# A change to a kernel

A Trainium2 kernel in raw Bass. Each change is traced through the code before it is run; then its result is given, and at the end why.

## The inputs

From the reference program:

~~~python
kernel_name = 'mk_lm_tower_d1_tok_ids512_r4_60e75c'
~~~

The reference program's inputs, by name, type and shape:

~~~text
x: int32 [32, 128]
L0_tok_token_emb: float32 [128, 128]
L0_tok_time_lin_w: float32 [64]
L0_tok_time_lin_b: float32 [64]
L0_tok_time_w: float32 [64]
L0_tok_time_b: float32 [64]
L0_tok_vel_w1: float32 [64]
L0_tok_vel_b1: float32 [64]
L0_tok_vel_w2: float32 [128, 64]
L0_tok_vel_b2: float32 [128]
L0_tok_vel_ln_g: float32 [128]
L0_tok_vel_ln_b: float32 [128]
L0_tok_dur_lin_w: float32 [64]
L0_tok_dur_lin_b: float32 [64]
L0_tok_dur_w: float32 [64]
L0_tok_dur_b: float32 [64]
L0_attn_W_qkv: float32 [128, 384]
L0_attn_b_qkv: float32 [384]
L0_attn_W_proj: float32 [128, 128]
L0_attn_b_proj: float32 [128]
L0_ffn_Ws: float32 [128, 8]
L0_ffn_bs: float32 [8]
L0_ffn_W1: float32 [8, 128, 512]
L0_ffn_b1: float32 [8, 512]
L0_ffn_W2: float32 [8, 512, 128]
L0_ffn_b2: float32 [8, 128]
~~~

## The kernel

This version passes the check below. Parts that the changes do not touch are left out, as marked.

~~~python
from contextlib import ExitStack
import concourse.bass as bass
import numpy as np
from concourse import mybir
ALU = mybir.AluOpType
ACT = mybir.ActivationFunctionType
AX = mybir.AxisListType
F32 = mybir.dt.float32
I32 = mybir.dt.int32
U32 = mybir.dt.uint32
BF16 = mybir.dt.bfloat16
P = 128
D = 128
H = 8
DH = D // H
HALF = D // 2
E = 8
F = 512
FC = F // P
TOKENS = 32 * 128
CAT, TIME0, NOTE0, VEL0, DUR0, VOCAB = 128, 128, 378, 410, 418, 668
TIME_STEPS = DUR_STEPS = 250
VEL_BINS = 32
ROWS = VOCAB + 1
TILES = -(-ROWS // P)
LAST = ROWS - (TILES - 1) * P
# ... lines 27 to 31 left out
SCALE = DH ** -0.5
BLOCKS = (ROWS - E) // P + E
# ... lines 34 to 42 stand in the diff
TWO_PI_BELOW = 6.283185
ROUND = 1.5 * 2.0 ** 23
PHASE_ROWS = 7
DATA_ROWS = 4
def vocabulary_rows():
    v = np.arange(TILES * P)
    rows = np.zeros((PHASE_ROWS, TILES * P), np.float32)
    time = (v >= TIME0) & (v < NOTE0)
    note = (v >= NOTE0) & (v < VEL0)
    dur = (v >= DUR0) & (v < VOCAB)
# ... lines 53 to 60 left out
def pitch_rows():
    i = np.arange(D // 4)
    rows = np.zeros((PHASE_ROWS - DATA_ROWS, D), np.float32)
    rows[0, 0::4] = rows[0, 1::4] = 2.0 ** -i / (2 * np.pi)
    rows[1, 2::4] = rows[1, 3::4] = (i + 1) / 12
# ... lines 66 to 74 stand in the diff
            return ctx.enter_context(nc.sbuf_tensor(name, shape, dt))
        def sem(name):
            return ctx.enter_context(nc.semaphore(name))
        tok_in = sb("tok_in", [P, DMA_JOBS], I32)
# ... lines 79 to 89 left out
        ident, upper = con[:, 0, :], con[:, 1, :]
# ... lines 91 to 96 left out
        bias3 = sb("bias3", [BIAS_ROWS, 3 * D + E], BF16)
        b_zv, b_proj, b_gate = bias3[:, 0:2 * D], bias3[:, 2 * D:3 * D], bias3[:, 3 * D:]
# ... lines 99 to 105 stand in the diff
        neg_half = sb("neg_half", [P, 2])
        tie_rank = sb("tie_rank", [P, E])
        expert_no = sb("expert_no", [1, E])
        block_no = sb("block_no", [1, BLOCKS])
        row_no = sb("row_no", [P, BLOCKS])
        slot_no = sb("slot_no", [P, HEAD_MM * P])
# ... lines 112 to 124 left out
        zmax = sb("zmax", [P, TILES, H, 1])
        prob = sb("prob", [P, TILES, D])
# ... lines 127 to 175 stand in the diff
        got, made = spent[:, 0:DMA_JOBS], spent[:, DMA_JOBS:JOBS]
        scratch = sb("scratch", [1, 8])
        ps = ctx.enter_context(nc.psum_tensor("ps", [P, 8, 512], F32))
        ps_lin = ps[:, 0, 0:5 * HALF].rearrange("p (t n) -> p t n", n=HALF)
        ps_sin = ps[:, 1, 0:7 * HALF].rearrange("p (t n) -> p t n", n=HALF)
        ps_vel = ps[:, 2, 0:P]
        ps_zv = [ps[:, g, :].rearrange("p (t k n) -> p t k n", t=2, k=2) for g in range(PAIRS)]
# ... lines 183 to 195 stand in the diff
                             "w2_in", "b2_in", "tok_loaded", "mm_loaded"))
        zeros_set = sem("zeros_set")
# ... lines 198 to 205 left out
        dve_seq = sem("dve_seq")
# ... lines 207 to 211 left out
        x1T_done = sem("x1T_done")
        wz_done = sem("wz_done")
# ... lines 214 to 226 stand in the diff
        exp_done = sem("exp_done")
        att_done = sem("att_done")
# ... lines 229 to 234 left out
        gate_done = sem("gate_done")
        lshift_done = sem("lshift_done")
# ... lines 237 to 242 stand in the diff
        blocks_done = sem("blocks_done")
        slack_out = sem("slack_out")
        rows_sorted = sem("rows_sorted")
        block_in = [sem(f"block_in{b}") for b in range(BLOCKS)]
        xT_ps = sem("xT_ps")
# ... lines 248 to 261 stand in the diff
        made_done = sem("made_done")
        DMA_PARTS = ((0, 6), (6, 12), (12, DMA_JOBS))
        rows_got = [sem(f"rows_got{i}") for i in range(len(DMA_PARTS))]
        out_done = sem("out_done")
        MM_BANK = 4
        MM_BANKS = -(-MM_JOBS // MM_BANK)
        ctx.enter_context(nc.allow_low_precision("sums of small whole numbers are exact"))
        def last_rows(t):
            return P if t < TILES - 1 else LAST
        block = ctx.enter_context(nc.Block())
        @block.sync
        def _(sp):
            sp.dma_start(ph_in[:, :], phases[:, :]).then_inc(phases_in, 16)
            sp.dma_start(rw[:, :], rows[:, :]).then_inc(rw_in, 16)
            sp.dma_start(h[:, 0, :], token_emb[:, :]).then_inc(emb_in, 16)
            sp.dma_start(w[:, :], weights[:, :]).then_inc(w_in, 16)
            sp.dma_start(con[:, :, :], consts[:, :, :]).then_inc(con_in, 16)
            sp.dma_start(vel_gb[:, :, :], vel_scale[:, :, :]).then_inc(scale_in, 16)
            sp.dma_start(tok_in[:, :], x_dma[:, :]).then_inc(tok_loaded, 16)
            sp.dma_start(mm_in[:, :], x_mm.broadcast_to([P, MM_TOKENS])).then_inc(mm_loaded, 16)
            sp.dma_start(w1_sb[:, :, :], w1[:, :, :]).then_inc(w1_in, 16)
# ... lines 283 to 305 stand in the diff
                             got[:, a:b, :]).then_inc(out_done, 16)
            sp.wait_ge(out_done, 16 * (len(DMA_PARTS) + MM_BANKS))
        @block.gpsimd
        def _(pool):
            seq = [0]
            def then(ins):
                seq[0] += 1
                ins.then_inc(pool_seq, 1)
                pool.wait_ge(pool_seq, seq[0])
            pool.memset(neg_half[:, :], -0.5)
            pool.memset(ones[:, :], 1.0)
# ... lines 317 to 322 stand in the diff
                      allow_small_or_imprecise_dtypes=True)
            pool.iota(slot_no[:, :], [[1, HEAD_MM * P]], base=0, channel_multiplier=0,
                      allow_small_or_imprecise_dtypes=True)
            pool.iota(row_no[:, :], [[P, BLOCKS]], base=0, channel_multiplier=1,
# ... lines 327 to 329 left out
            def inverse_root(n, at, m, r):
# ... lines 331 to 333 left out
                then(pool.tensor_scalar(ve[0:n, at, 0], m[0:n, at, 1], EPS, 0.0, ALU.add, ALU.add))
                pool.tensor_tensor(r[0:n, at, 0], ve[0:n, at, 0], neg_half[0:n, 0:k], ALU.pow).then_inc(rstd_done, 1)
            def residual(i, g):
                a = slice(2 * g, 2 * g + 2)
                pool.wait_ge(x1_done, i + 1)
                pool.tensor_tensor(hx[:, a, :], h[:, a, :], x1[:, a, :], ALU.add).then_inc(hx_done, 1)
# ... lines 340 to 343 left out
            row = rw[:, D:]
            then(pool.tensor_copy(part[:, :], row))
            then(pool.tensor_tensor(rest[:, :], row, part[:, :], ALU.subtract))
            then(pool.tensor_copy(bias3[:, :], rest[:, :]))
            pool.tensor_copy(bias3[0:1, :], part[0:1, :])
            pool.tensor_tensor(bias3[64:, :], rest[64:, :], bias3[64:, :], ALU.subtract).then_inc(bias_done, 1)
# ... lines 350 to 354 left out
            residual(1, PAIR_ORDER[1])
            residual(2, PAIR_ORDER[2])
# ... lines 357 to 382 stand in the diff
            act.wait_ge(zeros_set, 1)
            act.activation(scratch[:, 0:1], zeros[0:1, 0:1], ACT.Gelu)
            act.wait_ge(vel_loaded, 16)
            act.activation(vel_hid[0:HALF, VEL_AT:VEL_AT + N_VEL], vel_n, ACT.Gelu,
                           bias=vel_b1, scale=vel_w1).then_inc(vel_hidden, 1)
            act.activation(scratch[:, 1:2], zeros[0:1, 0:1], ACT.Sin)
# ... lines 389 to 392 left out
            act.activation(h_half[:, 2, :], ps_lin[:, 0, :], ACT.Copy)
            act.activation(h_half[:, 8:11:2, :], ps_lin[:, 3:5, :], ACT.Copy).then_inc(sines_done, 1)
            act.activation(scratch[:, 2:3], zeros[0:1, 0:1], ACT.Exp)
            def x1T_copy(i, g):
                act.wait_ge(x1T_ps, i + 1)
                act.activation(x1T[:, 2 * g:2 * g + 2, :], ps_turn[g], ACT.Copy).then_inc(x1T_done, 1)
# ... lines 399 to 402 left out
            def attT_copy(i, g):
                act.wait_ge(attT_ps, i + 1)
                act.activation(attT[:, 2 * g:2 * g + 2, :], ps_turn[g], ACT.Copy).then_inc(attT_done, 1)
            def x2T_copy(i, g):
                act.wait_ge(x2T_ps, i + 1)
                act.activation(x2T[:, 2 * g:2 * g + 2, :], ps_turn[g], ACT.Copy).then_inc(x2T_done, 1)
            for step, i in ((x1T_copy, 0), (x1T_copy, 1), (exps, 0), (x1T_copy, 2), (exps, 1), (attT_copy, 0),
                            (exps, 2), (attT_copy, 1), (attT_copy, 2), (x2T_copy, 0), (x2T_copy, 1), (x2T_copy, 2)):
                step(i, PAIR_ORDER[i])
# ... lines 412 to 431 stand in the diff
                a, b = c * MM_BANK, min(c * MM_BANK + MM_BANK, MM_JOBS)
                act.wait_ge(picked, c + 1)
                act.activation(made[:, a:b, :], ps[:, c, 0:(b - a) * D].rearrange("p (j n) -> p j n", n=D),
                               ACT.Copy).then_inc(made_done, 1)
# ... lines 436 to 438 left out
        @block.tensor
        def _(pe):
            def keep_warm(n):
                for _ in range(n):
                    pe.matmul(ps_idle, zeros[:, 0:P], zeros[:, :], start=True, stop=True)
            pe.wait_ge(zeros_set, 1)
            keep_warm(6)
            pe.wait_ge(phases_in, 16)
            pe.wait_ge(cols_scaled, 1)
            for at, t, cols in ((0, 0, slice(HALF, D)), (1, 1, slice(0, D)), (3, 2, slice(0, D)),
                                (5, 3, slice(HALF, D)), (6, 4, slice(HALF, D))):
                n = cols.stop - cols.start
                mm = pe.matmul(ps[:, 1, at * HALF:at * HALF + n], row_basis[:, t * P:(t + 1) * P],
                               sin_cols[:, cols], start=True, stop=True)
            mm.then_inc(sin_phases, 1)
            for t in range(TILES - 1):
                mm = pe.matmul(ps_lin[:, t, :], row_basis[:, t * P:(t + 1) * P], lin_cols, start=True, stop=True)
            mm.then_inc(lin_phases, 1)
# ... lines 457 to 463 left out
            def x1_turn(i, g):
# ... lines 465 to 468 left out
                for t in range(2):
                    mm = pe.transpose(ps_turn[g][:, t, :], x1[:, 2 * g + t, :], ident)
                mm.then_inc(x1T_ps, 1)
                bias = b_zv.rearrange("p (t m) -> p t m", t=1)
                pe.matmul(ps_zv[g].rearrange("p t k n -> p t (k n)"), ones_bf[0:BIAS_ROWS, :],
                          bias.broadcast_to([BIAS_ROWS, 2, 2 * D]), start=True, stop=False, skip_group_check=True)
            def scores(i, g):
# ... lines 476 to 478 left out
                for t in range(2):
                    mm = pe.matmul(ps_zv[g][:, t, :, :].rearrange("p k n -> p (k n)"), x1T[:, 2 * g + t, :],
                                   w_zv, start=False, stop=True, skip_group_check=True)
                mm.then_inc(zv_done, 1)
            def att_turn(i, g):
                keep_warm(2)
                pe.wait_ge(att_done, i + 1)
                for t in range(2):
                    mm = pe.transpose(ps_turn[g][:, t, :], att[:, 2 * g + t, :], ident)
                mm.then_inc(attT_ps, 1)
# ... lines 489 to 491 left out
            def project(i, g):
                pe.wait_ge(attT_done, i + 1)
                for t in range(2):
                    mm = pe.matmul(ps_o[g][:, t, :], attT[:, 2 * g + t, :], w_proj, start=False, stop=True,
                                   skip_group_check=True)
                mm.then_inc(o_done, 1)
            def x2_turn(i, g):
                keep_warm(2)
                pe.wait_ge(x2_done, i + 1)
                for t in range(2):
                    mm = pe.transpose(ps_turn[g][:, t, :], x2[:, 2 * g + t, :], ident)
                mm.then_inc(x2T_ps, 1)
            def gate(i, g):
                pe.wait_ge(x2T_done, i + 1)
                for t in range(2 * g, 2 * g + 2):
                    mm = pe.matmul(ps_gate[:, t, :], x2T[:, t, :], w_gate, start=False, stop=True,
                                   skip_group_check=True)
                if i == PAIRS - 1:
                    mm.then_inc(gate_done, 1)
            for step, i in ((x1_turn, 0), (x1_turn, 1), (scores, 0), (x1_turn, 2), (scores, 1), (scores, 2),
                            (att_turn, 0), (project, 0), (att_turn, 1), (project, 1), (att_turn, 2), (project, 2),
                            (x2_turn, 0), (gate, 0), (x2_turn, 1), (gate, 1), (x2_turn, 2), (gate, 2)):
                step(i, PAIR_ORDER[i])
# ... lines 515 to 569 stand in the diff
                for t in range(TILES):
                    n = last_rows(t)
                    mm = pe.matmul(ps_back[0:n, t, :], tail_pick[:, b - BACK_DMA, t * P:t * P + n], y[:, b, :],
                                   start=(b == BACK_DMA and t % 4 == 0), stop=(b == BLOCKS - 1),
# ... lines 574 to 589 stand in the diff
                        if j == 0:
                            pe.wait_ge(pick_done, t + 1)
                            pe.wait_ge(tab_done, t + 1)
                        n = last_rows(t)
                        mm = pe.matmul(ps[:, c, (j % MM_BANK) * D:(j % MM_BANK + 1) * D],
                                       pick[0:n, t, j * P:(j + 1) * P], tab[0:n, t, :],
                                       start=(t == 0), stop=(t == TILES - 1))
                mm.then_inc(picked, 1)
        @block.vector
        def _(dve):
            seq = [0]
            def then(ins):
# ... lines 602 to 607 stand in the diff
                dve.wait_ge(rstd_done, n_root[0])
            dve.memset(zeros[:, :].bitcast(U32), 0).then_inc(zeros_set, 1)
            dve.wait_ge(phases_in, 16)
            dve.tensor_scalar(sin_cols[0:DATA_ROWS, :], sin_cols[0:DATA_ROWS, :], float(1 / (2 * np.pi)), None,
                              ALU.mult).then_inc(cols_scaled, 1)
            dve.wait_ge(rw_in, 16)
            dve.tensor_tensor(rw[:, D:2 * D], rw[:, 0:D], rw[:, D:2 * D], ALU.subtract).then_inc(bz_done, 1)
            dve.wait_ge(sin_phases, 1)
            then(dve.tensor_scalar(turns[:, :, :], ps_sin, ROUND, ROUND, ALU.add, ALU.subtract))
            dve.tensor_tensor(frac[:, :, :], ps_sin, turns[:, :, :], ALU.subtract).then_inc(frac_done, 1)
# ... lines 618 to 621 left out
            def stat(src, m, g):
                for t in (2 * g, 2 * g + 1):
                    ins = dve.bn_stats(stats[:, t, :], src[:, t, :])
                then(ins)
                for t in (2 * g, 2 * g + 1):
                    ins = dve.bn_aggr(m[:, t, :], stats[:, t, :])
                ins.then_inc(var_done, 1)
            def norm(src, m, r, dst, done, g):
                root_ready()
                for t in (2 * g, 2 * g + 1):
                    ins = dve.tensor_scalar(dst[:, t, :], src[:, t, :], m[:, t, 0:1], r[:, t, :],
                                            ALU.subtract, ALU.mult)
                ins.then_inc(done, 1)
# ... lines 635 to 642 left out
            def shift(i, g):
# ... lines 644 to 647 left out
                dve.tensor_tensor(heads(zs[:, a, :]), z, wide(zmax[:, a, :, :]), ALU.subtract).then_inc(zs_done, 1)
            def weigh(i, g):
# ... lines 650 to 654 left out
                dve.tensor_tensor(heads(att[:, a, :]), heads(pv[:, a, :]), wide(zrec[:, a, :, :]),
                                  ALU.mult).then_inc(att_done, 1)
# ... lines 657 to 665 left out
            dve.tensor_tensor(w[:, D:2 * D], w[:, 0:D], w[:, D:2 * D], ALU.subtract).then_inc(wz_done, 1)
# ... lines 667 to 669 left out
            then(dve.tensor_tensor(h_half[:, 4:7:2, :], h_half[:, 4:7:2, :], ps_lin[:, 1:3, :], ALU.add))
            stat1(1, PAIR_ORDER[1])
            root_ready()
            then(dve.tensor_scalar(vn[0:n, :], ps_vel[0:n, :], mv[0:n, TILES, 0:1], rstd[0:n, TILES, :],
                                   ALU.subtract, ALU.mult))
            dve.wait_ge(scale_in, 16)
            then(dve.tensor_tensor(vn[0:n, :], vn[0:n, :], vel_gb[0:n, 0, :], ALU.mult))
            then(dve.tensor_tensor(vn[0:n, :], vn[0:n, :], vel_gb[0:n, 1, :], ALU.add))
            norm1(0, PAIR_ORDER[0])
            t = NOTES_AND_VEL
            then(dve.tensor_tensor(h[0:n, t, :], h[0:n, t, :], vn[0:n, :], ALU.add))
            stat1(2, PAIR_ORDER[2])
            norm1(1, PAIR_ORDER[1])
            dve.wait_ge(con_in, 16)
            dve.tensor_copy(upper_bf[:, :], upper).then_inc(upper_done, 1)
            dve.wait_ge(tok_loaded, 16)
            dve.tensor_scalar(tok[:, :], tok_in[:, :], float(VOCAB), 0.0, ALU.min, ALU.max).then_inc(tok_done, 1)
            for step, i in ((norm1, 2), (shift, 0), (shift, 1), (weigh, 0), (shift, 2),
                            (weigh, 1), (stat2, 0), (weigh, 2), (norm2, 0), (stat2, 1), (stat2, 2), (norm2, 1),
                            (norm2, 2)):
                step(i, PAIR_ORDER[i])
            dve.wait_ge(gate_done, 1)
            then(dve.tensor_reduce(lmax[:, :, :], ps_gate, AX.X, ALU.max))
            wide_max = lmax[:, :, :].broadcast_to([P, TILES, E])
            then(dve.tensor_tensor(best[:, :, :], ps_gate, wide_max, ALU.is_equal))
            dve.tensor_tensor(lshift[:, :, :], ps_gate, wide_max, ALU.subtract).then_inc(lshift_done, 1)
            dve.wait_ge(consts_set, 1)
# ... lines 697 to 803 stand in the diff
    from concourse.bass_utils import run_bass_kernel_spmd as _run
# ... lines 805 to 807 left out
    sines = _np.zeros((PHASE_ROWS, HALF + D), f32)
# ... lines 809 to 813 left out
    vel = _np.zeros((HALF + 1, 2 * P + 2 + N_VEL), f32)
# ... lines 815 to 844 left out
    for name in arrays:
        arrays[name] = _np.ascontiguousarray(arrays[name])
        args.append(nc.dram_tensor(name, arrays[name].shape, mybir.dt.from_np(arrays[name].dtype),
                                   kind="ExternalInput").ap())
    args.append(nc.dram_tensor("out", (TOKENS, D), F32, kind="ExternalOutput").ap())
# ... lines 850 to 852 left out
~~~

## The check

Each version is built for the chip and then run in the instruction-level simulator with its race detector on. The run must end, and the outputs must be finite and agree with the reference within bounds. A version can fail by a data race, a semaphore race, a deadlock, NaN or inf, wrong values, a read of memory that it has not written, or a refusal by the build. The simulator fills memory that was never written with NaN and refuses most reads of bytes that still belong to an earlier tile.

## Change 1, to the kernel above

~~~diff
--- before.py
+++ after.py
@@ -34,9 +34,10 @@
 HEAD_MM = 4
 TAIL_MM = 3
 BACK_DMA = BLOCKS - TAIL_MM
+WIDE = 2 * D + 1
 BIAS_ROWS = 65
 JOBS = TOKENS // P
-MM_JOBS = 14
+MM_JOBS = 13
 DMA_JOBS = JOBS - MM_JOBS
 MM_TOKENS = MM_JOBS * P
 DMA_TOKENS = DMA_JOBS * P
@@ -66,9 +67,10 @@
     rows[2, 1::2] = 1 / 4
     return rows
 def build(nc, x_dma, x_mm, phases, vel, vel_scale, consts, token_emb, weights, rows, w1, w2, b2, out):
-    x2_sorted = nc.dram_tensor("x2_sorted", [ROWS + P - 1, D], F32)
-    y_blocks = nc.dram_tensor("y_blocks", [BACK_DMA * P + 1, D], F32)
-    table = nc.dram_tensor("table", [ROWS, D], F32)
+    rows_by_expert = nc.dram_tensor("rows_by_expert", [ROWS + P - 1, WIDE], F32)
+    row_slots = nc.dram_tensor("row_slots", [ROWS, 1], U32)
+    y_blocks = nc.dram_tensor("y_blocks", [BLOCKS * P, D], F32)
+    y_early = nc.dram_tensor("y_early", [BACK_DMA * P + 1, D], F32)
     PAIR_ORDER = (0, 2, 1)
     with ExitStack() as ctx:
         def sb(name, shape, dt=F32):
@@ -99,7 +101,7 @@
         w1_sb = sb("w1_sb", [P, E, F + FC])
         w2_sb = sb("w2_sb", [P, E, FC, D])
         b2_sb = sb("b2_sb", [P, E, D])
-        zeros = sb("zeros", [P, F], BF16)
+        zeros = sb("zeros", [P, 2 * WIDE], BF16)
         ones = sb("ones", [P, P])
         ones_bf = sb("ones_bf", [P, P], BF16)
         upper_bf = sb("upper_bf", [P, P], BF16)
@@ -127,49 +129,45 @@
         zsum = sb("zsum", [P, TILES, H, 1])
         zrec = sb("zrec", [P, TILES, H, 1])
         pv = sb("pv", [P, TILES, D])
-        h2 = sb("h2", [P, TILES, D])
-        x2 = sb("x2", [P, TILES, D])
+        wide_rows = sb("wide_rows", [P, TILES, WIDE])
+        x2, h2, pmax = wide_rows[:, :, 0:D], wide_rows[:, :, D:2 * D], wide_rows[:, :, 2 * D:]
         x2T = sb("x2T", [P, TILES, P])
         lmax = sb("lmax", [P, TILES, 1])
         lshift = sb("lshift", [P, TILES, E])
         lexp = sb("lexp", [P, TILES, E])
         lsum = sb("lsum", [P, TILES, 1])
-        pmax = sb("pmax", [P, TILES, 1])
         best = sb("best", [P, TILES, E])
         omax = sb("omax", [P, TILES, 1])
         onehot = sb("onehot", [P, TILES, E], BF16)
+        less = sb("less", [P, TILES, E], BF16)
         n_rows = sb("n_rows", [P, E])
         n_blocks = sb("n_blocks", [P, E])
         nil = sb("nil", [P, E])
-        row_end = sb("row_end", [P, E])
-        block_end = sb("block_end", [P, E])
-        row_start = sb("row_start", [P, 1, E])
-        block_start = sb("block_start", [P, 1, E])
-        slot_start = sb("slot_start", [P, 1, E])
+        block_start = sb("block_start", [P, 1, E + 1])
         place = sb("place", [P, 2, TILES, E])
         source = sb("source", [P, TILES, 1], U32)
         slot = sb("slot", [P, TILES, 1])
+        slot_int = sb("slot_int", [P, TILES, 1], U32)
         slot_back = sb("slot_back", [P, TILES, 1], U32)
         head_pick = sb("head_pick", [P, TILES, HEAD_MM * P])
         diag = sb("diag", [P, TILES, P])
         slot_row = sb("slot_row", [P, ROWS])
         tail_pick = sb("tail_pick", [P, TAIL_MM, ROWS])
-        begun = sb("begun", [1, BLOCKS, E])
-        ended = sb("ended", [1, BLOCKS, E])
-        offset = sb("offset", [1, 1, E])
+        ended = sb("ended", [1, BLOCKS, E - 1])
+        skipped = sb("skipped", [1, BLOCKS, E - 1])
+        padding = sb("padding", [1, 1, E])
         sums = sb("sums", [1, 2, BLOCKS, 1])
         block_expert = sb("block_expert", [1, BLOCKS], I32)
         block_row = sb("block_row", [1, BLOCKS], I32)
-        xb = sb("xb", [P, BLOCKS - HEAD_MM, D])
-        xT_head = sb("xT_head", [P, HEAD_MM, P])
+        xb = sb("xb", [P, BLOCKS, WIDE])
         xT = sb("xT", [P, 2, P])
         w1_now = sb("w1_now", [P, 3, F + FC])
-        hid = sb("hid", [P, 2, FC, P])
         act_hid = sb("act_hid", [P, 2, FC, P])
         y = sb("y", [P, BLOCKS, D])
         y_row = sb("y_row", [P, TILES, D])
         tab = sb("tab", [P, TILES, D])
         tok = sb("tok", [P, DMA_JOBS], U32)
+        tok_slot = sb("tok_slot", [P, DMA_JOBS], U32)
         mm_tok = mm_in.bitcast(F32)
         pick = sb("pick", [P, TILES, MM_TOKENS])
         spent = attention.rearrange("p i t d -> p (i t) d")
@@ -183,13 +181,12 @@
         ps_o = [ps[:, g, 0:2 * P].rearrange("p (t n) -> p t n", n=P) for g in range(PAIRS)]
         ps_turn = [ps[:, PAIRS + g, 0:2 * P].rearrange("p (t n) -> p t n", n=P) for g in range(PAIRS)]
         ps_gate = ps[:, 6, 0:TILES * E].rearrange("p (t e) -> p t e", e=E)
-        ps_rank = ps[:, 6, 64:64 + (TILES + 1) * E].rearrange("p (t e) -> p t e", e=E)
+        ps_rank = ps[:, 6, 64:64 + 2 * (TILES + 1) * E].rearrange("p (k t e) -> p k t e", k=2, e=E)
         ps_idle = ps[:, 7, :]
         ps_xT = [ps[:, i, 0:P] for i in (0, 1)]
         ps_hid = [ps[:, i, :].rearrange("p (c n) -> p c n", n=P) for i in (2, 3)]
         ps_y = [ps[:, i, 0:P] for i in (4, 5)]
-        ps_head = ps[:, 0, :]
-        ps_slot = ps[:, 4:6, :].rearrange("p b n -> p (b n)")[:, 0:ROWS]
+        ps_slot = ps[:, 6:8, :].rearrange("p b n -> p (b n)")[:, 0:ROWS]
         ps_back = ps[:, 6:8, :].rearrange("p b n -> p (b n)").rearrange("p (t n) -> p t n", n=D)
         phases_in, vel_loaded, scale_in, con_in, emb_in, w_in, rw_in, w1_in, w2_in, b2_in, tok_loaded, mm_loaded = (
             sem(n) for n in ("phases_in", "vel_loaded", "scale_in", "con_in", "emb_in", "w_in", "rw_in", "w1_in",
@@ -214,13 +211,10 @@
         bz_done = sem("bz_done")
         bias_done = sem("bias_done")
         head_picks = sem("head_picks")
-        head_ps = sem("head_ps")
-        head_done = sem("head_done")
         diag_done = sem("diag_done")
         slot_row_ps = sem("slot_row_ps")
         tail_picks = sem("tail_picks")
         back_ps = sem("back_ps")
-        zero_row_out = sem("zero_row_out")
         hx_done = sem("hx_done")
         zv_done = sem("zv_done")
         zs_done = sem("zs_done")
@@ -237,6 +231,8 @@
         lexp_done = sem("lexp_done")
         onehot_done = sem("onehot_done")
         upper_done = sem("upper_done")
+        less_done = sem("less_done")
+        pmax_done = sem("pmax_done")
         rank_done = sem("rank_done")
         source_done = sem("source_done")
         slot_done = sem("slot_done")
@@ -248,14 +244,18 @@
         xT_done = sem("xT_done")
         w1_staged = sem("w1_staged")
         up_done = sem("up_done")
-        biased = sem("biased")
         gelu_done = sem("gelu_done")
         down_done = sem("down_done")
         y_done = sem("y_done")
+        y_read = sem("y_read")
+        zero_row_out = sem("zero_row_out")
+        early_out = sem("early_out")
         y_out = sem("y_out")
+        experts_done = sem("experts_done")
+        slots_out = sem("slots_out")
+        tok_slots = sem("tok_slots")
         y_back = [sem(f"y_back{t}") for t in range(TILES)]
         tab_done = sem("tab_done")
-        table_out = sem("table_out")
         tok_done = sem("tok_done")
         pick_done = sem("pick_done")
         picked = sem("picked")
@@ -283,23 +283,26 @@
             sp.dma_start(w2_sb[:, :, :, :], w2[:, :, :, :]).then_inc(w2_in, 16)
             sp.dma_start(b2_sb[:, :, :], b2.broadcast_to([P, E, D])).then_inc(b2_in, 16)
             sp.wait_ge(zeros_set, 1)
-            zero_rows = zeros[:, 0:2 * D].bitcast(F32)
-            sp.dma_start(x2_sorted.ap()[ROWS:, :], zero_rows[0:P - 1, :]).then_inc(slack_out, 16)
-            sp.dma_start(y_blocks.ap()[BACK_DMA * P:, :], zero_rows[0:1, :]).then_inc(zero_row_out, 16)
+            zero_rows = zeros.bitcast(F32)
+            sp.dma_start(rows_by_expert.ap()[ROWS:, :], zero_rows[0:P - 1, :]).then_inc(slack_out, 16)
+            sp.dma_start(y_early.ap()[BACK_DMA * P:, :], zero_rows[0:1, 0:D]).then_inc(zero_row_out, 16)
+            sp.wait_ge(slot_done, 1)
+            full = (TILES - 1) * P
+            sp.dma_start(row_slots.ap()[0:full, :].rearrange("(t p) n -> p t n", p=P),
+                         slot_int[:, 0:TILES - 1, :]).then_inc(slots_out, 16)
+            sp.dma_start(row_slots.ap()[full:, :], slot_int[0:LAST, TILES - 1, :]).then_inc(slots_out, 16)
             sp.wait_ge(blocks_done, 1)
             sp.wait_ge(slack_out, 16)
             sp.wait_ge(rows_sorted, TILES * 16)
-            for b in range(HEAD_MM, BLOCKS):
+            for b in range(BLOCKS):
+                a = D if b < HEAD_MM else 0
                 row = sp.value_load(block_row[0:1, b:b + 1], min_val=0, max_val=ROWS - 1)
-                sp.dma_start(xb[:, b - HEAD_MM, :], x2_sorted.ap()[bass.ds(row, P), :]).then_inc(block_in[b], 16)
-            for b in range(BACK_DMA):
+                sp.dma_start(xb[:, b, a:], rows_by_expert.ap()[bass.ds(row, P), a:]).then_inc(block_in[b], 16)
+            for b in range(BLOCKS):
                 sp.wait_ge(y_done, b + 1)
+                if b < BACK_DMA:
+                    sp.dma_start(y_early.ap()[b * P:(b + 1) * P, :], y[:, b, :]).then_inc(early_out, 16)
                 sp.dma_start(y_blocks.ap()[b * P:(b + 1) * P, :], y[:, b, :]).then_inc(y_out, 16)
-            sp.wait_ge(tab_done, TILES)
-            full = (TILES - 1) * P
-            sp.dma_start(table.ap()[0:full, :].rearrange("(t p) n -> p t n", p=P),
-                         tab[:, 0:TILES - 1, :]).then_inc(table_out, 16)
-            sp.dma_start(table.ap()[full:, :], tab[0:LAST, TILES - 1, :]).then_inc(table_out, 16)
             for c, (a, b) in enumerate(DMA_PARTS):
                 sp.wait_ge(rows_got[c], (b - a) * 16)
                 sp.dma_start(out[0:DMA_TOKENS, :].rearrange("(p j) n -> p j n", p=P)[:, a:b, :],
@@ -317,6 +320,8 @@
             pool.memset(ones_bf[:, :], 1.0)
             pool.memset(nil[:, :], 0.0)
             pool.memset(onehot[:, TILES - 1, :], 0.0)
+            pool.memset(less[:, TILES - 1, :], 0.0)
+            pool.memset(block_start[:, 0, 0:1], 0.0)
             pool.iota(tie_rank[:, :], [[-1, E]], base=E, channel_multiplier=0, allow_small_or_imprecise_dtypes=True)
             pool.iota(expert_no[:, :], [[1, E]], base=0, channel_multiplier=0, allow_small_or_imprecise_dtypes=True)
             pool.iota(block_no[:, :], [[1, BLOCKS]], base=0, channel_multiplier=0,
@@ -357,26 +362,32 @@
             for g in PAIR_ORDER:
                 pair_root(g, mv2, rstd2)
             pool.wait_ge(source_done, 1)
+            pool.wait_ge(pmax_done, 1)
             for t in range(TILES):
                 n = last_rows(t)
                 pool.indirect_dma_start(
-                    out=x2_sorted.ap()[:, :], out_offset=bass.IndirectOffsetOnAxis(ap=source[0:n, t, :], axis=0),
-                    in_=x2[0:n, t, :], in_offset=None).then_inc(rows_sorted, 16)
-            pool.wait_ge(slot_done, 1)
+                    out=rows_by_expert.ap()[:, :], out_offset=bass.IndirectOffsetOnAxis(ap=source[0:n, t, :], axis=0),
+                    in_=wide_rows[0:n, t, :], in_offset=None).then_inc(rows_sorted, 16)
+            pool.wait_ge(tok_done, 1)
+            pool.wait_ge(slots_out, 2 * 16)
+            for j in range(DMA_JOBS):
+                pool.indirect_dma_start(
+                    out=tok_slot[:, j:j + 1], out_offset=None, in_=row_slots.ap()[:, :],
+                    in_offset=bass.IndirectOffsetOnAxis(ap=tok[:, j:j + 1], axis=0)).then_inc(tok_slots, 16)
             pool.wait_ge(zero_row_out, 16)
-            pool.wait_ge(y_out, BACK_DMA * 16)
+            pool.wait_ge(early_out, BACK_DMA * 16)
             for t in range(TILES):
                 n = last_rows(t)
                 pool.indirect_dma_start(
-                    out=y_row[0:n, t, :], out_offset=None, in_=y_blocks.ap()[:, :],
+                    out=y_row[0:n, t, :], out_offset=None, in_=y_early.ap()[:, :],
                     in_offset=bass.IndirectOffsetOnAxis(ap=slot_back[0:n, t, :], axis=0)).then_inc(y_back[t], 16)
-            pool.wait_ge(tok_done, 1)
-            pool.wait_ge(table_out, 2 * 16)
+            pool.wait_ge(tok_slots, DMA_JOBS * 16)
+            pool.wait_ge(y_out, BLOCKS * 16)
             for c, (a, b) in enumerate(DMA_PARTS):
                 for j in range(a, b):
                     pool.indirect_dma_start(
-                        out=got[:, j, :], out_offset=None, in_=table.ap()[:, :],
-                        in_offset=bass.IndirectOffsetOnAxis(ap=tok[:, j:j + 1], axis=0)).then_inc(rows_got[c], 16)
+                        out=got[:, j, :], out_offset=None, in_=y_blocks.ap()[:, :],
+                        in_offset=bass.IndirectOffsetOnAxis(ap=tok_slot[:, j:j + 1], axis=0)).then_inc(rows_got[c], 16)
         @block.scalar
         def _(act):
             act.dma_start(vel_in[:, :], vel[:, :]).then_inc(vel_loaded, 16)
@@ -412,20 +423,21 @@
             act.wait_ge(lshift_done, 1)
             act.activation(lexp[:, :, :], lshift[:, :, :], ACT.Exp).then_inc(lexp_done, 1)
             def xT_copy(b):
-                act.wait_ge(xT_ps, b + 1 - HEAD_MM)
-                if b >= HEAD_MM + 2:
+                act.wait_ge(xT_ps, b + 1)
+                if b >= 2:
                     act.wait_ge(up_done, b - 1)
                 act.activation(xT[:, b % 2, :], ps_xT[b % 2], ACT.Copy).then_inc(xT_done, 1)
             def gelu(b):
-                act.wait_ge(biased, b + 1)
+                act.wait_ge(up_done, b + 1)
                 if b >= 2:
                     act.wait_ge(down_done, b - 1)
-                act.activation(act_hid[:, b % 2, :, :], hid[:, b % 2, :, :], ACT.Gelu).then_inc(gelu_done, 1)
+                for c in range(FC):
+                    act.activation(act_hid[:, b % 2, c, :], ps_hid[b % 2][:, c, :], ACT.Gelu,
+                                   bias=w1_now[:, b % 3, F + c:F + c + 1]).then_inc(gelu_done, 1)
             act.activation(scratch[:, 3:4], zeros[0:1, 0:1], ACT.Gelu)
-            act.wait_ge(head_ps, 1)
-            act.activation(xT_head.rearrange("p b n -> p (b n)"), ps_head, ACT.Copy).then_inc(head_done, 1)
+            xT_copy(0)
             for b in range(BLOCKS):
-                if HEAD_MM <= b + 1 < BLOCKS:
+                if b + 1 < BLOCKS:
                     xT_copy(b + 1)
                 gelu(b)
             for c in range(MM_BANKS):
@@ -515,55 +527,57 @@
             keep_warm(6)
             pe.wait_ge(onehot_done, 1)
             pe.wait_ge(upper_done, 1)
-            pe.matmul(ps_rank[:, 0:TILES, :], upper_bf[:, :], onehot[:, :, :], start=True, stop=False,
+            def both(ap, n):
+                return ap.rearrange("p (k t) e -> p k t e", k=1).broadcast_to([P, 2, n, E])
+            pe.matmul(ps_rank[:, :, 0:TILES, :], upper_bf[:, :], both(onehot, TILES), start=True, stop=False,
                       skip_group_check=True)
             for s in range(1, TILES + 1):
-                mm = pe.matmul(ps_rank[:, s:TILES + 1, :], ones_bf[:, :], onehot[:, 0:TILES + 1 - s, :],
-                               start=False, stop=(s == TILES), skip_group_check=True)
+                mm = pe.matmul(ps_rank[:, :, s:TILES + 1, :], ones_bf[:, :], both(onehot[:, 0:TILES + 1 - s, :],
+                               TILES + 1 - s), start=False, stop=False, skip_group_check=True)
+            pe.wait_ge(less_done, 1)
+            for s in range(TILES):
+                mm = pe.matmul(ps_rank[:, 1, 0:TILES, :], ones_bf[:, :],
+                               less[:, s:s + 1, :].broadcast_to([P, TILES, E]), start=False, stop=(s == TILES - 1),
+                               skip_group_check=True)
             mm.then_inc(rank_done, 1)
-            for t in range(TILES):
-                n = last_rows(t)
-                pe.wait_ge(head_picks, t + 1)
-                mm = pe.matmul(ps_head, x2[0:n, t, :], head_pick[0:n, t, :], start=(t == 0), stop=(t == TILES - 1))
-            mm.then_inc(head_ps, 1)
-            pe.wait_ge(diag_done, 1)
-            across = diag.rearrange("p t n -> p (t n)")
-            for a, b in ((0, 512), (512, ROWS)):
-                mm = pe.matmul(ps_slot[:, a:b], ones[:, :], across[:, a:b], start=True, stop=True)
-            mm.then_inc(slot_row_ps, 1)
-            pe.wait_ge(blocks_done, 1)
             pe.wait_ge(w2_in, 16)
             def turn(b):
-                pe.wait_ge(block_in[b], 16)
-                if b == HEAD_MM:
-                    pe.wait_ge(head_done, 1)
-                if b >= HEAD_MM + 2:
-                    pe.wait_ge(xT_done, b - 1 - HEAD_MM)
-                pe.transpose(ps_xT[b % 2], xb[:, b - HEAD_MM, :], ident).then_inc(xT_ps, 1)
+                if b >= 2:
+                    pe.wait_ge(xT_done, b - 1)
+                if b < HEAD_MM:
+                    for t in range(TILES):
+                        n = last_rows(t)
+                        pe.wait_ge(head_picks, (1 if b == 0 else TILES + 1) + t)
+                        mm = pe.matmul(ps_xT[b % 2], x2[0:n, t, :], head_pick[0:n, t, b * P:(b + 1) * P],
+                                       start=(t == 0), stop=(t == TILES - 1))
+                    mm.then_inc(xT_ps, 1)
+                else:
+                    pe.wait_ge(block_in[b], 16)
+                    pe.transpose(ps_xT[b % 2], xb[:, b, 0:D], ident).then_inc(xT_ps, 1)
             def up(b):
                 pe.wait_ge(w1_staged, b + 1)
-                if b < HEAD_MM:
-                    pe.wait_ge(head_done, 1)
-                else:
-                    pe.wait_ge(xT_done, b + 1 - HEAD_MM)
+                pe.wait_ge(xT_done, b + 1)
                 if b >= 2:
-                    pe.wait_ge(biased, b - 1)
+                    pe.wait_ge(gelu_done, FC * (b - 1))
                 for c in range(FC):
-                    mm = pe.matmul(ps_hid[b % 2][:, c, :], w1_now[:, b % 3, c * P:(c + 1) * P],
-                                   xT_head[:, b, :] if b < HEAD_MM else xT[:, b % 2, :],
+                    mm = pe.matmul(ps_hid[b % 2][:, c, :], w1_now[:, b % 3, c * P:(c + 1) * P], xT[:, b % 2, :],
                                    start=True, stop=True)
                 mm.then_inc(up_done, 1)
             def down(b):
                 e = pe.value_load(block_expert[0:1, b:b + 1], min_val=0, max_val=E - 1)
-                pe.wait_ge(gelu_done, b + 1)
-                if b == 0:
-                    pe.wait_ge(tail_picks, 1)
                 if b >= 2:
-                    pe.wait_ge(y_done, b - 1)
+                    pe.wait_ge(y_read, b - 1)
                 for c in range(FC):
+                    pe.wait_ge(gelu_done, FC * b + c + 1)
                     mm = pe.matmul(ps_y[b % 2], act_hid[:, b % 2, c, :], w2_sb[:, bass.ds(e, 1), c, :],
                                    start=(c == 0), stop=(c == FC - 1))
                 mm.then_inc(down_done, 1)
+            def spread_slots():
+                pe.wait_ge(diag_done, 1)
+                across = diag.rearrange("p t n -> p (t n)")
+                for a, b in ((0, 512), (512, ROWS)):
+                    mm = pe.matmul(ps_slot[:, a:b], ones[:, :], across[:, a:b], start=True, stop=True)
+                mm.then_inc(slot_row_ps, 1)
             def back(b):
                 pe.wait_ge(y_done, b + 1)
                 pe.wait_ge(tail_picks, 1 + TAIL_MM)
@@ -574,16 +588,20 @@
                                    skip_group_check=True)
                 if b == BLOCKS - 1:
                     mm.then_inc(back_ps, 1)
+            turn(0)
+            pe.wait_ge(experts_done, 1)
             up(0)
+            turn(1)
             for b in range(BLOCKS):
                 if b + 1 < BLOCKS:
                     up(b + 1)
-                if HEAD_MM <= b + 2 < BLOCKS:
+                if b + 2 < BLOCKS:
                     turn(b + 2)
                 down(b)
-                if b - 1 >= BACK_DMA:
-                    back(b - 1)
-            back(BLOCKS - 1)
+                if b == 2:
+                    spread_slots()
+            for b in range(BACK_DMA, BLOCKS):
+                back(b)
             for c in range(MM_BANKS):
                 for j in range(c * MM_BANK, min(c * MM_BANK + MM_BANK, MM_JOBS)):
                     for t in range(TILES):
@@ -602,6 +620,12 @@
                 seq[0] += 1
                 ins.then_inc(dve_seq, 1)
                 dve.wait_ge(dve_seq, seq[0])
+            def tick(ins):
+                seq[0] += 1
+                ins.then_inc(dve_seq, 1)
+                return seq[0]
+            def after(n):
+                dve.wait_ge(dve_seq, n)
             n_root = [0]
             def root_ready():
                 n_root[0] += 1
@@ -697,107 +721,119 @@
             then(dve.tensor_tensor(best[:, :, :], best[:, :, :],
                                    tie_rank.rearrange("p (a e) -> p a e", a=1).broadcast_to([P, TILES, E]), ALU.mult))
             then(dve.tensor_reduce(omax[:, :, :], best[:, :, :], AX.X, ALU.max))
-            for a, b, n in ((0, TILES - 1, P), (TILES - 1, TILES, LAST)):
-                ins = dve.tensor_tensor(onehot[0:n, a:b, :], best[0:n, a:b, :],
-                                        omax[0:n, a:b, :].broadcast_to([n, b - a, E]), ALU.is_equal)
-            ins.then_inc(onehot_done, 1)
+            for dst, src, op, done in ((onehot, best, ALU.is_equal, onehot_done),
+                                       (less, tie_rank.rearrange("p (a e) -> p a e", a=1).broadcast_to([P, TILES, E]),
+                                        ALU.is_lt, less_done)):
+                for a, b, n in ((0, TILES - 1, P), (TILES - 1, TILES, LAST)):
+                    ins = dve.tensor_tensor(dst[0:n, a:b, :], src[0:n, a:b, :],
+                                            omax[0:n, a:b, :].broadcast_to([n, b - a, E]), op)
+                ins.then_inc(done, 1)
             dve.wait_ge(lexp_done, 1)
             then(dve.tensor_reduce(lsum[:, :, :], lexp[:, :, :], AX.X, ALU.add))
-            dve.reciprocal(pmax[:, :, :], lsum[:, :, :])
+            dve.reciprocal(pmax[:, :, :], lsum[:, :, :]).then_inc(pmax_done, 1)
             dve.wait_ge(rank_done, 1)
-            then(dve.tensor_copy(n_rows[:, :], ps_rank[:, TILES, :]))
-            then(dve.tensor_tensor_scan(row_end[:, :], n_rows[:, :], nil[:, :], 0.0, ALU.add, ALU.add))
-            then(dve.tensor_tensor(row_start[:, 0, :], row_end[:, :], n_rows[:, :], ALU.subtract))
-            def places(k, start, dst):
-                ranks = ps_rank[:, 0:TILES, :]
-                then(dve.tensor_tensor(place[:, k, :, :], ranks, start[:, :, :].broadcast_to([P, TILES, E]), ALU.add))
-                then(dve.tensor_tensor(place[:, k, :, :], place[:, k, :, :], onehot[:, :, :], ALU.mult))
-                return dve.tensor_reduce(dst[:, :, :], place[:, k, :, :], AX.X, ALU.add)
-            places(0, row_start, source).then_inc(source_done, 1)
-            then(dve.tensor_scalar(n_blocks[:, :], n_rows[:, :], (P - 1) / 2, 1 / P, ALU.add, ALU.mult))
-            then(dve.tensor_scalar(n_blocks[:, :], n_blocks[:, :], ROUND, ROUND, ALU.add, ALU.subtract))
-            then(dve.tensor_tensor_scan(block_end[:, :], n_blocks[:, :], nil[:, :], 0.0, ALU.add, ALU.add))
-            then(dve.tensor_tensor(block_start[:, 0, :], block_end[:, :], n_blocks[:, :], ALU.subtract))
-            then(dve.tensor_scalar(slot_start[:, 0, :], block_start[:, 0, :], float(P), None, ALU.mult))
-            then(places(1, slot_start, slot))
-            for t in range(TILES):
-                dve.tensor_scalar(head_pick[:, t, :], slot_no[:, :], slot[:, t, :], None, ALU.is_equal
-                                  ).then_inc(head_picks, 1)
-            grid = [1, BLOCKS, E]
+            total = ps_rank[:, 0, TILES, :]
+            rounded = tick(dve.tensor_scalar(n_blocks[:, :], total, (P - 1) / 2, 1 / P, ALU.add, ALU.mult))
+            placed = tick(dve.tensor_tensor(place[:, 1, :, :], ps_rank[:, 1, 0:TILES, :], onehot[:, :, :], ALU.mult))
+            after(rounded)
+            rounded = tick(dve.tensor_scalar(n_blocks[:, :], n_blocks[:, :], ROUND, ROUND, ALU.add, ALU.subtract))
+            after(placed)
+            dve.tensor_reduce(source[:, :, :], place[:, 1, :, :], AX.X, ALU.add).then_inc(source_done, 1)
+            after(rounded)
+            then(dve.tensor_tensor_scan(block_start[:, 0, 1:], n_blocks[:, :], nil[:, :], 0.0, ALU.add, ALU.add))
+            placed = tick(dve.scalar_tensor_tensor(
+                place[:, 0, :, :], block_start[:, :, 0:E].broadcast_to([P, TILES, E]), float(P),
+                ps_rank[:, 0, 0:TILES, :], ALU.mult, ALU.add))
+            grid = [1, BLOCKS, E - 1]
             number = block_no.rearrange("p (b e) -> p b e", e=1)
-            dve.tensor_tensor(begun[:, :, :], number.broadcast_to(grid), block_start[0:1, :, :].broadcast_to(grid),
-                              ALU.is_ge)
-            dve.tensor_tensor(ended[:, :, :], number.broadcast_to(grid),
-                              block_end[0:1, :].rearrange("p (b e) -> p b e", b=1).broadcast_to(grid), ALU.is_ge)
-            then(dve.tensor_tensor(offset[:, :, :], row_start[0:1, :, :], slot_start[0:1, :, :], ALU.subtract))
-            then(dve.tensor_tensor(begun[:, :, :], begun[:, :, :], ended[:, :, :], ALU.subtract))
-            dve.tensor_tensor(ended[:, :, :], begun[:, :, :],
-                              expert_no.rearrange("p (b e) -> p b e", b=1).broadcast_to(grid), ALU.mult)
-            then(dve.tensor_tensor(begun[:, :, :], begun[:, :, :], offset[:, :, :].broadcast_to(grid), ALU.mult))
-            dve.tensor_reduce(block_expert.rearrange("p (b e) -> p b e", e=1), ended[:, :, :], AX.X, ALU.add)
-            then(dve.tensor_reduce(sums[:, 0, :, :], begun[:, :, :], AX.X, ALU.add))
-            then(dve.scalar_tensor_tensor(sums[:, 1, :, :], number, float(P), sums[:, 0, :, :], ALU.mult, ALU.add))
-            dve.tensor_scalar(block_row[:, :], sums[:, 1, :, 0], float(ROWS - 1), None, ALU.min).then_inc(blocks_done, 1)
-            dve.tensor_scalar(slot_back[:, :, :], slot[:, :, :], float(BACK_DMA * P), None, ALU.min
-                              ).then_inc(slot_done, 1)
-            dve.wait_ge(blocks_done, 1)
+            compared = tick(dve.tensor_tensor(ended[:, :, :], number.broadcast_to(grid),
+                                              block_start[0:1, :, 1:E].broadcast_to(grid), ALU.is_ge))
+            after(placed)
+            placed = tick(dve.tensor_tensor(place[:, 0, :, :], place[:, 0, :, :], onehot[:, :, :], ALU.mult))
+            after(compared)
+            dve.tensor_reduce(block_expert.rearrange("p (b e) -> p b e", e=1), ended[:, :, :], AX.X, ALU.add
+                              ).then_inc(experts_done, 1)
+            after(placed)
+            then(dve.tensor_reduce(slot[:, :, :], place[:, 0, :, :], AX.X, ALU.add))
+            def head_picking(a, b):
+                for t in range(TILES):
+                    dve.tensor_scalar(head_pick[:, t, a * P:b * P], slot_no[:, a * P:b * P], slot[:, t, :], None,
+                                      ALU.is_equal).then_inc(head_picks, 1)
+            head_picking(0, 1)
+            dve.wait_ge(experts_done, 1)
             dve.wait_ge(w1_in, 16)
             dve.wait_ge(b2_in, 16)
             def stage(b):
                 e = dve.value_load(block_expert[0:1, b:b + 1], min_val=0, max_val=E - 1)
                 if b >= 3:
                     dve.wait_ge(up_done, b - 2)
-                    dve.wait_ge(biased, b - 2)
+                    dve.wait_ge(gelu_done, FC * (b - 2))
                 dve.tensor_copy(w1_now[:, b % 3, :], w1_sb[:, bass.ds(e, 1), :].rearrange("p a n -> p (a n)")
                                 ).then_inc(w1_staged, 1)
                 return e
-            def bias(b):
-                dve.wait_ge(up_done, b + 1)
-                if b >= 2:
-                    dve.wait_ge(gelu_done, b - 1)
-                b1 = w1_now[:, b % 3, F:].rearrange("p (c n) -> p c n", n=1).broadcast_to([P, FC, P])
-                dve.tensor_tensor(hid[:, b % 2, :, :], ps_hid[b % 2], b1, ALU.add).then_inc(biased, 1)
-            def finish(b, e):
+            def add_bias(b, e):
                 dve.wait_ge(down_done, b + 1)
                 dve.tensor_tensor(y[:, b, :], ps_y[b % 2], b2_sb[:, bass.ds(e, 1), :].rearrange("p a n -> p (a n)"),
-                                  ALU.add).then_inc(y_done, 1)
-            experts = [stage(0), stage(1)]
+                                  ALU.add).then_inc(y_read, 1)
+            def weigh_and_add(b):
+                dve.wait_ge(y_read, b + 1)
+                dve.wait_ge(block_in[b], 16)
+                dve.scalar_tensor_tensor(y[:, b, :], y[:, b, :], xb[:, b, 2 * D:], xb[:, b, D:2 * D],
+                                         ALU.mult, ALU.add).then_inc(y_done, 1)
+            experts = [stage(0)]
+            dve.tensor_copy(slot_int[:, :, :], slot[:, :, :])
+            dve.tensor_scalar(slot_back[:, :, :], slot[:, :, :], float(BACK_DMA * P), None, ALU.min
+                              ).then_inc(slot_done, 1)
+            then(dve.scalar_tensor_tensor(padding[:, 0, :], n_blocks[0:1, :], -float(P), ps_rank[0:1, 0, TILES, :],
+                                          ALU.mult, ALU.add))
+            then(dve.tensor_tensor(skipped[:, :, :], ended[:, :, :], padding[:, :, 0:E - 1].broadcast_to(grid),
+                                   ALU.mult))
+            then(dve.tensor_reduce(sums[:, 0, :, :], skipped[:, :, :], AX.X, ALU.add))
+            then(dve.scalar_tensor_tensor(sums[:, 1, :, :], number, float(P), sums[:, 0, :, :], ALU.mult, ALU.add))
+            dve.tensor_scalar(block_row[:, :], sums[:, 1, :, 0], float(ROWS - 1), None, ALU.min).then_inc(blocks_done, 1)
+            experts.append(stage(1))
+            head_picking(1, HEAD_MM)
             for t in range(TILES):
                 ins = dve.tensor_scalar(diag[:, t, :], ident, slot[:, t, :], None, ALU.mult)
             ins.then_inc(diag_done, 1)
             dve.wait_ge(mm_loaded, 16)
             then(dve.tensor_scalar(mm_tok[:, :], mm_in[:, :], float(VOCAB), 0.0, ALU.min, ALU.max))
-            dve.wait_ge(slot_row_ps, 1)
-            dve.tensor_copy(slot_row[:, :], ps_slot).then_inc(tail_picks, 1)
-            dve.wait_ge(tail_picks, 1)
+            def copy_slots():
+                dve.wait_ge(slot_row_ps, 1)
+                dve.tensor_copy(slot_row[:, :], ps_slot).then_inc(tail_picks, 1)
             def tail_picking(i):
+                if i == 0:
+                    dve.wait_ge(tail_picks, 1)
                 dve.tensor_scalar(tail_pick[:, i, :], slot_row[:, :], row_no[:, BACK_DMA + i:BACK_DMA + i + 1], None,
                                   ALU.is_equal).then_inc(tail_picks, 1)
             def picking(t):
                 dve.tensor_scalar(pick[:, t, :], mm_tok[:, :], row_no[:, t:t + 1], None, ALU.is_equal
                                   ).then_inc(pick_done, 1)
-            spare = [(picking, t) for t in range(TILES)] + [(tail_picking, i) for i in range(TAIL_MM)]
+            def spare(b):
+                if 2 <= b < 2 + TILES:
+                    picking(b - 2)
+                elif b == 2 + TILES:
+                    copy_slots()
+                elif b == 3 + TILES:
+                    for i in range(TAIL_MM):
+                        tail_picking(i)
             for b in range(BLOCKS):
-                bias(b)
                 if b + 2 < BLOCKS:
                     experts.append(stage(b + 2))
-                if b >= 1:
-                    finish(b - 1, experts[b - 1])
-                if spare:
-                    step, i = spare.pop(0)
-                    step(i)
-            finish(BLOCKS - 1, experts[-1])
+                add_bias(b, experts[b])
+                if b > HEAD_MM:
+                    weigh_and_add(b)
+                elif b == HEAD_MM:
+                    weigh_and_add(b - 1)
+                    weigh_and_add(b)
+                elif b >= 1:
+                    weigh_and_add(b - 1)
+                spare(b)
+            dve.wait_ge(back_ps, 1)
             for t in range(TILES):
                 n = last_rows(t)
                 dve.wait_ge(y_back[t], 16)
-                ins = dve.scalar_tensor_tensor(y_row[0:n, t, :], y_row[0:n, t, :], pmax[0:n, t, :], h2[0:n, t, :],
-                                               ALU.mult, ALU.add)
-            then(ins)
-            dve.wait_ge(back_ps, 1)
-            for t in range(TILES):
-                n = last_rows(t)
-                dve.scalar_tensor_tensor(tab[0:n, t, :], ps_back[0:n, t, :], pmax[0:n, t, :], y_row[0:n, t, :],
-                                         ALU.mult, ALU.add).then_inc(tab_done, 1)
+                dve.tensor_tensor(tab[0:n, t, :], ps_back[0:n, t, :], y_row[0:n, t, :], ALU.add).then_inc(tab_done, 1)
 def kernel(**inputs):
     import numpy as _np
     import concourse.bacc as _bacc
~~~

### Trace

1. Hunks in order, with TILES = 6, LAST = 29, BLOCKS = 661 // 128 + 8 = 13, BACK_DMA = 10.
 - Constants: WIDE = 257; MM_JOBS 14 to 13, so DMA_JOBS = 19.
 - DRAM: `rows_by_expert` [796, 257], `row_slots` [669, 1], `y_blocks` [1664, 128], `y_early` [1281, 128].
 - `zeros` goes from [P, F] to [P, 2 * WIDE] BF16.
 - SBUF: `wide_rows` holds x2, h2 and pmax as views; `less`, `slot_int`, `tok_slot`, `skipped`, `padding` are new; `hid` and `xT_head` go.
 - PSUM: `ps_rank` doubles in bank 6; `ps_slot` moves to banks 6 and 7; `ps_head` goes.
 - Semaphores: `biased`, `head_ps`, `head_done`, `table_out` go; `less_done`, `pmax_done`, `y_read`, `early_out`, `experts_done`, `slots_out`, `tok_slots` come.
 - sync: slots are written to DRAM, wide rows are loaded, y is stored twice.
 - gpsimd: scatter of wide rows, gather of slots, final gather from `y_blocks`.
 - scalar: GELU takes its bias and reads PSUM directly, four instructions per block.
 - tensor: doubled ranks, head turns in xT banks, slots spread after block 2.
 - vector: the sort, staging, bias and weighting are reordered.

2. `zeros` first, since unchanged code reads it. New shape: 2 * 257 = 514 BF16 columns, formerly 512. Writer: `dve.memset(zeros[:, :].bitcast(U32), 0)`, 1028 bytes a partition, which is 257 words exactly, so the bitcast holds. `zero_rows = zeros.bitcast(F32)` is [128, 257], and `zero_rows[0:P - 1, :]` matches rows 669 to 795 of `rows_by_expert` at width 257. `zero_rows[0:1, 0:D]` matches the one spare row of `y_early`. Those uses close.

3. The other whole-tile reader is `pe.matmul(ps_idle, zeros[:, 0:P], zeros[:, :], start=True, stop=True)` in `keep_warm`. Is it altered by any hunk? The tensor hunk starts at old line 515, where `keep_warm(6)` is context, while the definition stands near line 441 among the printed unchanged lines. So the moving operand is now [128, 514]. The output is `ps_idle = ps[:, 7, :]`, context in the diff, from `ps` of [P, 8, 512], so [128, 512]. The stationary operand `zeros[:, 0:P]` stays [128, 128].

4. What does a 514-column moving operand mean? The product is [128, 514] against an output of [128, 512]: the shapes disagree by two columns. The Trainium skill's TensorE page gives the moving operand a maximum of 128 by 512 for all dtypes, and its PSUM page limits one matmul output to one 2 KiB bank, 512 fp32 columns. Bank 7 is the last bank, so two further columns would not fit in PSUM either. Is the call reached? `pe.wait_ge(zeros_set, 1)` is followed by `keep_warm(6)` unconditionally, and it is traced when the kernel is built. The first trip already carries 514 columns. Nothing printed slices the operand back to F.

5. Remaining places. The rank matmul: `both(onehot, TILES)` views [P, 6, 8] as k = 1 and broadcasts to [P, 2, n, E]. `onehot` is [P, 6, 8], output `ps_rank[:, :, 0:6, :]` is 2 * 6 * 8 = 96 columns. At s = 1 the output is tiles 1 to 6, six tiles, and the input `onehot[:, 0:6, :]`; at s = 6, one tile each. The columns run from 64 to 64 + 112 = 176, inside bank 6, past the gate's 0 to 47. The less sums at s = 0 to 5 broadcast one tile over six. These agree.

6. Is the rows-by-expert order right? `less` is `tie_rank < omax`, with tie_rank = 8 - e and omax = 8 - expert, so it is 1 for e above the row's expert. Summing over all rows at column e counts rows with smaller experts, which is the row start. Rows of tile 5 beyond 29 are zeroed by `pool.memset(less[:, TILES - 1, :], 0.0)`; `consts_set` is awaited earlier on vector. It closes.

7. block_row: slots skipped before block b sum `n_rows - 128 * n_blocks`, negative, over experts whose block end is at most b; b * 128 plus that sum is the packed row. `block_expert` counts seven ends, so its greatest value is 7. Both agree with E - 1 columns.

8. Scalar's counts: `gelu` increments four times per block. `down(b)` waits 4b + c + 1, `up(b)` waits 4(b - 1) for the block two before, `stage(b)` waits 4(b - 2) before overwriting slot b % 3. At b = 3 stage waits 4, block 0's four GELUs. These are consistent.

9. Does the vector loop deadlock? At b = 0 vector stages 2, then waits down 1, which needs GELU 0, up 0, and `head_picks` 6, all earlier. turn(1) waits `head_picks` 7 to 12, emitted after stage(1), ahead of the loop. turn(2) waits on `xT_done` 1. spread_slots follows down(2), and vector's `copy_slots` is at b = 8. weigh_and_add(3) falls at b = 4 with its block load. No cycle appears in the printed lines.

10. Is `ps_slot` in banks 6 and 7 clear of the rank reads? Vector reads `ps_rank` for padding before `diag_done`, on which spread_slots waits; vector's queue is in order, and `then` waits on padding's completion. `ps_back` reuses the banks after `tail_picks` 4, behind the copy of the slots. This is ordered.

11. The final gather needs `tok_slot` below 1664 and tokens up to VOCAB = 668, the last of 669 rows. `y_out` reaches 13 * 16 before `pool.wait_ge(y_out, BLOCKS * 16)` passes. Each wide-row load of 128 rows from at most row 668 ends at 796, the exact DRAM height. It stays in range.

12. Weighing: the sort, counts and bank order hold as far as printed. The certain fault is in step 4: widening `zeros` to 514 columns makes `keep_warm` multiply a 514-column operand into a 512-column bank, over the matmul limit. It is met while the instructions are made, before any simulated schedule. The forecast is a refusal by the build on that matmul's shape.

Verdict before the run: the build refuses it (chance of passing: 4 in 100).

### Result

The version was refused by the build.

~~~text
ValueError: Your last dimension for row_slots ap.ap=[[1, 128], [128, 5]] isn't contiguous! This results in O(n) DMAs for 1 element each. Fix or silence with `dma_start(..., allow_slow_non_contiguous=True)` or `with nc.allow_non_contiguous_dma(reason=...)`, which add [1, 1] padding
  line 886, in kernel: build(nc, *args)
  line 272, in build: @block.sync
  line 291, in _: sp.dma_start(row_slots.ap()[0:full, :].rearrange("(t p) n -> p t n", p=P),
~~~

## Trying a fix

The build refuses the `row_slots` store. The table is [669, 1], so `rearrange("(t p) n -> p t n", p=P)` over 640 rows leaves `[[1, 128], [128, 5]]` once the one-element dim drops out: five single elements per partition, 128 apart. The added `row_slots` line and this store set it off. A repair has to supply a contiguous last dim on both sides. The tail store and the gather into `tok_slot[:, j:j+1]` also move one-element rows. Giving table, source and destination two equal columns mends the refused store and keeps the row index; the last gather then takes column 0. Sync is traced before tensor, so step 4's fault was not reached: `zeros` has 514 columns against `ps_idle`'s 512. Slicing the operand to F mends that.

~~~diff
--- before.py
+++ after.py
@@ -69,5 +69,5 @@
 def build(nc, x_dma, x_mm, phases, vel, vel_scale, consts, token_emb, weights, rows, w1, w2, b2, out):
     rows_by_expert = nc.dram_tensor("rows_by_expert", [ROWS + P - 1, WIDE], F32)
-    row_slots = nc.dram_tensor("row_slots", [ROWS, 1], U32)
+    row_slots = nc.dram_tensor("row_slots", [ROWS, 2], U32)
     y_blocks = nc.dram_tensor("y_blocks", [BLOCKS * P, D], F32)
     y_early = nc.dram_tensor("y_early", [BACK_DMA * P + 1, D], F32)
@@ -148,5 +148,5 @@
         source = sb("source", [P, TILES, 1], U32)
         slot = sb("slot", [P, TILES, 1])
-        slot_int = sb("slot_int", [P, TILES, 1], U32)
+        slot_int = sb("slot_int", [P, TILES, 2], U32)
         slot_back = sb("slot_back", [P, TILES, 1], U32)
         head_pick = sb("head_pick", [P, TILES, HEAD_MM * P])
@@ -168,5 +168,5 @@
         tab = sb("tab", [P, TILES, D])
         tok = sb("tok", [P, DMA_JOBS], U32)
-        tok_slot = sb("tok_slot", [P, DMA_JOBS], U32)
+        tok_slot = sb("tok_slot", [P, DMA_JOBS, 2], U32)
         mm_tok = mm_in.bitcast(F32)
         pick = sb("pick", [P, TILES, MM_TOKENS])
@@ -373,5 +373,5 @@
             for j in range(DMA_JOBS):
                 pool.indirect_dma_start(
-                    out=tok_slot[:, j:j + 1], out_offset=None, in_=row_slots.ap()[:, :],
+                    out=tok_slot[:, j, :], out_offset=None, in_=row_slots.ap()[:, :],
                     in_offset=bass.IndirectOffsetOnAxis(ap=tok[:, j:j + 1], axis=0)).then_inc(tok_slots, 16)
             pool.wait_ge(zero_row_out, 16)
@@ -388,5 +388,5 @@
                     pool.indirect_dma_start(
                         out=got[:, j, :], out_offset=None, in_=y_blocks.ap()[:, :],
-                        in_offset=bass.IndirectOffsetOnAxis(ap=tok_slot[:, j:j + 1], axis=0)).then_inc(rows_got[c], 16)
+                        in_offset=bass.IndirectOffsetOnAxis(ap=tok_slot[:, j, 0:1], axis=0)).then_inc(rows_got[c], 16)
         @block.scalar
         def _(act):
@@ -453,5 +453,5 @@
             def keep_warm(n):
                 for _ in range(n):
-                    pe.matmul(ps_idle, zeros[:, 0:P], zeros[:, :], start=True, stop=True)
+                    pe.matmul(ps_idle, zeros[:, 0:P], zeros[:, 0:F], start=True, stop=True)
             pe.wait_ge(zeros_set, 1)
             keep_warm(6)
@@ -782,5 +782,5 @@
                                          ALU.mult, ALU.add).then_inc(y_done, 1)
             experts = [stage(0)]
-            dve.tensor_copy(slot_int[:, :, :], slot[:, :, :])
+            dve.tensor_copy(slot_int[:, :, :], slot[:, :, :].broadcast_to([P, TILES, 2]))
             dve.tensor_scalar(slot_back[:, :, :], slot[:, :, :], float(BACK_DMA * P), None, ALU.min
                               ).then_inc(slot_done, 1)
~~~

Every transfer that touches `row_slots` now ends in two adjacent words on both sides, and the number of DMAs and semaphore counts stay the same. `keep_warm` again multiplies 512 columns into one bank. The two wider SBUF tensors add 100 bytes a partition before padding, which is small, but the space total is not printed. What remains is a second fault in the large rewrite, such as a race or a count, hidden because tracing stopped on sync; passing is more likely than not. Chance of passing: 72 in 100.

The patched version passed the check.

The pass confirms that two adjacent words per slot satisfy the build and that the patched version's results agree with the reference; it was not run on a chip. The patch cures the fault. It gives up the one-word table, since every slot is now stored and gathered twice. The patch made these edits together, so its pass does not prove the need for the `keep_warm` slice, or for widening the tail store and the gather. Nor does a repair have to supply a contiguous last dim, as was said before the run: the message itself also offers `allow_slow_non_contiguous=True` or `nc.allow_non_contiguous_dma`, which was not tried here.

## Why change 1 failed

The rule that decides the case is the builder's own: in raw Bass, a DMA's last dimension has to be contiguous, unless the kernel explicitly allows a slow non-contiguous transfer. The Trainium skill's DMA page agrees that a strided last dim costs one descriptor per element.

The kernel before the change used the same rearrange on `table`, but there `n` was D = 128 contiguous floats, which protected it.

On a chip. The build refuses this version, so no program exists and nothing reaches a chip.

The trace in hindsight. The forecast of a refusal by the build was right. The cause was wrong: step 4 decided it, on the operand in `keep_warm`. Step 12 is false where it makes "a refusal by the build on that matmul's shape" the first fault: the refusal came in `@block.sync`, which stands before `@block.tensor`.

Step 1 notes that "slots are written to DRAM", but no later step forms that store's access pattern.

The 514 against 512 count in step 4 is correct. The patched version slices `zeros[:, 0:F]`, so it does not have that mismatch; what the builder would say of it is not known, since the failing build stopped earlier. That refusal alone left steps 5 to 11 untested; the patched version keeps nearly all the lines that they trace, and it passed.

To carry over. When a change reuses a DMA rearrange such as `"(t p) n -> p t n"` on a tensor whose rows shrink to one element, write out the resulting [step, count] pairs and check that the last one still steps by one, or that the kernel explicitly allows a non-contiguous transfer there.
